# A change to a kernel

A Trainium2 kernel in Tile. Each change is traced through the code before it is run; then its result is given, and at the end why.

## The reference

~~~python
import numpy as np
import jax
import jax.numpy as jnp
def _softmax(x, axis=-1):
    return jax.nn.softmax(x, axis=axis)
def _gelu(x):
    return jax.nn.gelu(x, approximate=True)
def _silu(x):
    return jax.nn.silu(x)
def _sigmoid(x):
    return jax.nn.sigmoid(x)
def _layernorm(x, axis=-1, eps=1e-05):
    m = jnp.mean(x, axis=axis, keepdims=True)
    v = jnp.var(x, axis=axis, keepdims=True)
    return (x - m) / jnp.sqrt(v + eps)
def _scatter_add(tgt, idx, src, axis=0):
    return tgt.at[idx].add(src)
def _segment_sum(src, seg, n):
    return jax.ops.segment_sum(src, seg, n)
kernel_name = 'mk_xattn_seq_d1_seqx_r4_088bf2'
def setup_inputs(seed: int=0):
    np.random.seed(seed)
    _w = jnp.asarray
    def _rec_inputs():
        import jax
        import jax.numpy as jnp
        _rk = jax.random.key(seed)
        x = -0.000719 + 1.001 * jax.random.normal(jax.random.fold_in(_rk, 1), (8, 112, 320), jnp.float32)
        _lenS = 112 - jax.random.randint(jax.random.fold_in(_rk, 7), (8,), 0, max(1, 112 // 4) + 1, jnp.int32)
        _lenS2 = 375 - jax.random.randint(jax.random.fold_in(_rk, 8), (8,), 0, max(1, 375 // 4) + 1, jnp.int32)
        _ctx_2048P = jax.random.normal(jax.random.fold_in(_rk, 11), (8, 16, 512), jnp.float32)
        _ctx_2048c = jax.random.dirichlet(jax.random.fold_in(_rk, 511), 0.3 * jnp.ones((16,), jnp.float32), (8, 375))
        _ctx_2048t = jnp.einsum('bsk,bkd->bsd', _ctx_2048c, _ctx_2048P)
        _ctx_2048t = _ctx_2048t * jax.lax.rsqrt(jnp.mean(jnp.square(_ctx_2048t)) + 1e-12) * 0.953939
        ctx_2048 = 0.00257118 + 0.99863 * (_ctx_2048t + 0.3 * jax.random.normal(jax.random.fold_in(_rk, 611), (8, 375, 512), jnp.float32))
        fside_S_0 = jax.random.uniform(jax.random.fold_in(_rk, 12), (112,), jnp.float32, 0.0, 0.999706)
        return (x, ctx_2048, fside_S_0)
    x, ctx_2048, fside_S_0 = _rec_inputs()
    def _L0_xattn_setup():
        import jax, jax.numpy as jnp
        import numpy as np
        HEADS = 20
        NUM_TOKENS = 4
        IP_SCALE = 1.0
        SEM_SCALE = 0.5
        RESCALE = 1.0
        EPS = 1e-12
        def _l2norm(x, axis=-1):
            n = jnp.sqrt(jnp.sum(x * x, axis=axis, keepdims=True))
            return x / jnp.maximum(n, EPS)
        key = jax.random.key(seed)
        ks = jax.random.split(key, 10)
        B, S, C = (2, 256, 320)
        T, E = (81, 512)
        inp = {'hidden_states': jax.random.normal(ks[0], (B, S, C), jnp.float32), 'encoder_hidden_states': jax.random.normal(ks[1], (B, T, E), jnp.float32), 'spatial_mask': jax.random.uniform(ks[2], (S,), jnp.float32), 'W_q': jax.random.normal(ks[3], (C, C), jnp.float32) * C ** (-0.5), 'W_k': jax.random.normal(ks[4], (E, C), jnp.float32) * E ** (-0.5), 'W_v': jax.random.normal(ks[5], (E, C), jnp.float32) * E ** (-0.5), 'W_k_ip': jax.random.normal(ks[6], (E, C), jnp.float32) * E ** (-0.5), 'W_v_ip': jax.random.normal(ks[7], (E, C), jnp.float32) * E ** (-0.5), 'W_out': jax.random.normal(ks[8], (C, C), jnp.float32) * C ** (-0.5), 'b_out': jnp.zeros((C,), jnp.float32)}
        return inp
    _L0_xattn_all = _L0_xattn_setup()
    _L0_xattn_in = {k: v for k, v in _L0_xattn_all.items() if k in ('W_q', 'W_k', 'W_v', 'W_k_ip', 'W_v_ip', 'W_out', 'b_out')}
    del _L0_xattn_all
    return {'x': x, 'ctx_2048': ctx_2048, 'fside_S_0': fside_S_0, 'L0_xattn_W_q': _L0_xattn_in['W_q'], 'L0_xattn_W_k': _L0_xattn_in['W_k'], 'L0_xattn_W_v': _L0_xattn_in['W_v'], 'L0_xattn_W_k_ip': _L0_xattn_in['W_k_ip'], 'L0_xattn_W_v_ip': _L0_xattn_in['W_v_ip'], 'L0_xattn_W_out': _L0_xattn_in['W_out'], 'L0_xattn_b_out': _L0_xattn_in['b_out']}
def reference(x, ctx_2048, fside_S_0, L0_xattn_W_q, L0_xattn_W_k, L0_xattn_W_v, L0_xattn_W_k_ip, L0_xattn_W_v_ip, L0_xattn_W_out, L0_xattn_b_out):
    import jax
    import jax.numpy as jnp
    def _L0_xattn_ref(hidden_states, encoder_hidden_states, spatial_mask, W_q, W_k, W_v, W_k_ip, W_v_ip, W_out, b_out):
        import jax, jax.numpy as jnp
        import numpy as np
        HEADS = 20
        NUM_TOKENS = 4
        IP_SCALE = 1.0
        SEM_SCALE = 0.5
        RESCALE = 1.0
        EPS = 1e-12
        def _l2norm(x, axis=-1):
            n = jnp.sqrt(jnp.sum(x * x, axis=axis, keepdims=True))
            return x / jnp.maximum(n, EPS)
        B, S, C = hidden_states.shape
        H = HEADS
        Dh = C // H
        attn_scale = Dh ** (-0.5)
        residual = hidden_states
        text_ehs = encoder_hidden_states[:, :-NUM_TOKENS]
        ip_ehs = encoder_hidden_states[:, -NUM_TOKENS:]
        def heads(x):
            return x.reshape(B, -1, H, Dh).transpose(0, 2, 1, 3)
        q = heads(hidden_states @ W_q)
        k_t = heads(text_ehs @ W_k)
        v_t = heads(text_ehs @ W_v)
        scores_t = jnp.einsum('bhsd,bhtd->bhst', q, k_t) * attn_scale
        probs_t = jax.nn.softmax(scores_t, axis=-1)
        text_out = jnp.einsum('bhst,bhtd->bhsd', probs_t, v_t)
        text_out = text_out.transpose(0, 2, 1, 3).reshape(B, S, C)
        k_ip = heads(ip_ehs @ W_k_ip)
        v_ip = heads(ip_ehs @ W_v_ip)
        attn_scores = jnp.einsum('bhsd,bhnd->bhsn', q, k_ip) * attn_scale
        qsem = jnp.einsum('bhst,bte->bhse', probs_t, text_ehs)
        qsem = _l2norm(qsem)
        ip_n = _l2norm(ip_ehs)
        sem = jnp.einsum('bhse,bne->bhsn', qsem, ip_n)
        sem = jax.lax.stop_gradient(sem)
        fused = attn_scores + SEM_SCALE * sem
        probs_ip = jax.nn.softmax(fused, axis=-1)
        probs_ip = probs_ip * spatial_mask[None, None, :, None]
        ip_out = jnp.einsum('bhsn,bhnd->bhsd', probs_ip, v_ip)
        ip_out = ip_out.transpose(0, 2, 1, 3).reshape(B, S, C)
        out = text_out + IP_SCALE * ip_out
        out = out @ W_out + b_out
        out = out + residual
        return out / RESCALE
    x = _L0_xattn_ref(x, ctx_2048, fside_S_0, L0_xattn_W_q, L0_xattn_W_k, L0_xattn_W_v, L0_xattn_W_k_ip, L0_xattn_W_v_ip, L0_xattn_W_out, L0_xattn_b_out)
    return x
_drawn_inputs = setup_inputs
def setup_inputs(seed=0):
    import zlib
    import numpy as np
    out = dict(_drawn_inputs(seed))
    spreads = {'L0_xattn_b_out': (0.0, 0.1)}
    factors = {}
    for name, (base, spread) in spreads.items():
        noise = np.random.default_rng([zlib.crc32(name.encode()), seed]).standard_normal(out[name].shape)
        drawn = base * np.exp(spread * noise) if base else spread * noise
        out[name] = jnp.asarray(drawn.astype(out[name].dtype))
    for name, factor in factors.items():
        out[name] = (out[name] * factor).astype(out[name].dtype)
    return out
~~~

## The kernel

This version passes the check below. Parts that the changes do not touch are left out, as marked.

~~~python
from contextlib import ExitStack
import concourse.bass as bass
import concourse.tile as tile
from concourse import mybir
from concourse.masks import make_identity
from concourse._compat import with_exitstack
F32 = mybir.dt.float32
AF = mybir.ActivationFunctionType
ALU = mybir.AluOpType
AX = mybir.AxisListType
HEADS = 20
NIP = 4
SEM_SCALE = 0.5
EPS = 1e-12
@with_exitstack
def kernel_body(
    ctx: ExitStack,
    tc: tile.TileContext,
    x: bass.AP,
    ehs: bass.AP,
    smask: bass.AP,
    w_q: bass.AP,
# ... lines 23 to 29 left out
):
    nc = tc.nc
    P = 128
    B, S, C = x.shape
    T, E = ehs.shape[1:]
    H = HEADS
    D = C // H
    TT = T - NIP
    NT = (T + P - 1) // P
    TP = NT * P
    NE = E // P
    HC = P // D
    NC = (C + P - 1) // P
    CP = NC * P
    FULL = C // P
    REST = C - FULL * P
    RG = 32
    HN = H * NIP
    KH = (TT + 1) // 2
    VW = NIP + 1 + D
    UW = TT + VW
    UV = UW - D
    SCALE = D ** -0.5
    N = B * NIP
    LEAD = 2
    GROUP = 4
    NG = H // GROUP
    BLK = TP // RG
    QN = P // RG
    WC = [UW - c * P for c in range(NT)]
    GCOL = [sum(WC[:c]) for c in range(NT + 1)]
    GW = GCOL[NT]
    UCOL = QN * GW
    assert (H, D, NC, NT, P) == (20, 16, 3, 3, 128) and RG == 2 * D
    DEAL = ((0, 1, 2, 3), (3, 1, 2, 0), (2, 3, 0, 1))
    def dealt(b, c):
        return DEAL[c] if b > 0 else DEAL[0]
    groups = [[i * HC + 2 * a + r for a in range(GROUP)] for i in range(2) for r in range(2)]
    groups.append([2 * HC + 2 * (a % 2) + a // 2 for a in range(GROUP)])
    const = ctx.enter_context(tc.tile_pool(name="const", bufs=1))
    io = ctx.enter_context(tc.tile_pool(name="io", bufs=2))
    work = ctx.enter_context(tc.tile_pool(name="work", bufs=2))
    small = ctx.enter_context(tc.tile_pool(name="small", bufs=3))
    dram = ctx.enter_context(tc.tile_pool(name="dram", bufs=2, space=bass.MemoryType.DRAM))
    ps_qd = ctx.enter_context(tc.tile_pool(name="ps_qd", bufs=4, space=bass.MemoryType.PSUM))
    ps_sc = ctx.enter_context(tc.tile_pool(name="ps_sc", bufs=2, space=bass.MemoryType.PSUM))
    ps_mm = ctx.enter_context(tc.tile_pool(name="ps_mm", bufs=2, space=bass.MemoryType.PSUM))
    turn = []
    pools = {"mm": ps_mm, "sc": ps_sc, "qd": ps_qd}
    def bank(name, spare=False):
        tag = turn.pop(0) if turn else "sc" if spare else "mm"
        return pools[tag].tile([P, 512], F32, tag=tag, name=name)
# ... lines 82 to 85 left out
    x_sb = const.tile([S, B, C], F32, tag="x_sb", name="x_sb")
    XW = C // QN
    x_in = const.tile([P, 2 * S // RG, NC * RG], F32, tag="x_in", name="x_in")
    wq_sb = const.tile([P, NC, CP], F32, tag="wq_sb", name="wq_sb")
    wk_sb = const.tile([P, NE, C], F32, tag="wk_sb", name="wk_sb")
    wv_sb = const.tile([P, NE, C], F32, tag="wv_sb", name="wv_sb")
    wip = work.tile([P, UCOL], F32, tag="u", name="wip")
    wkip_sb = wip[:, : NE * C].rearrange("p (e f) -> p e f", f=C)
    wvip_sb = wip[:, NE * C : 2 * NE * C].rearrange("p (e f) -> p e f", f=C)
    wo_sb = const.tile([P, NC, C], F32, tag="wo_sb", name="wo_sb")
    CH = C // 2
    wvt = const.tile([P, 4, 2, CH], F32, tag="wvt", name="wvt")
    early = wvt.rearrange("p i k f -> p (i k f)")[:N, : 2 * E].rearrange("p (i f) -> p i f", f=E)
    ip_sb = early[:, 0]
    sm_sb = const.tile([S, 1], F32, tag="sm_sb", name="sm_sb")
    bias_sb = const.tile([S, C], F32, tag="bias_sb", name="bias_sb")
    def load_channels(eng, t, w):
        eng.dma_start(t[:, :FULL, :C], w[: FULL * P, :].rearrange("(i p) f -> p i f", p=P))
        eng.dma_start(t[:REST, FULL, :C], w[FULL * P :, :])
    def load_embed(eng, t, w):
        eng.dma_start(t[:, :, :C], w.rearrange("(p e) f -> p e f", e=NE))
    def chunk(t, e):
        return t.rearrange("t (p e) -> t e p", e=NE)[:, e, :]
    def load_ctx(b):
        ct = io.tile([P, NT, E], F32, tag="ct", name=f"ct_{b}")
# ... lines 111 to 134 left out
    wv_in = work.tile([P, BLK, P], F32, tag="xgT", name="wv_in")
# ... lines 136 to 138 left out
    def blocks_of(bs):
        t0, n = bs[0] * S, -(-len(bs) * S // RG)
        return min(t0, B * S - n * RG), n
    def load_turned(eng, bs):
        t0, n = blocks_of(bs)
        rows = x.rearrange("b s c -> (b s) c")[t0 : t0 + n * RG, :]
        for q in range(QN):
            eng.dma_start(
                x_in[q * RG : (q + 1) * RG, :n, :XW],
                rows[:, q * XW : (q + 1) * XW].rearrange("(j i) c -> i j c", i=RG),
            )
    ident = const.tile([P, P], F32, tag="ident", name="ident")
# ... lines 151 to 155 left out
    loaded[1] = load_ctx(1)
    def load_query_weights(eng, quadrants):
        for q in quadrants:
            w = w_q[q * XW : (q + 1) * XW, :]
            own = slice(q * RG, (q + 1) * RG)
            eng.dma_start(
                wq_sb[own, :FULL, :C], w[: FULL * RG, :].rearrange("(i c) f -> c i f", c=RG)
            )
            last = XW - FULL * RG
            eng.dma_start(wq_sb[q * RG : q * RG + last, FULL, :C], w[FULL * RG :, :])
    half = const.tile([P, NT, P], F32, tag="half", name="half")
    def halves(c):
        nc.gpsimd.memset(half[:, c, :], 1.0)
        for p, q in enumerate(DEAL[c]):
            nc.gpsimd.memset(half[p * RG : (p + 1) * RG, c, q * RG : (q + 1) * RG], 0.5)
    halves(0)
    waker = const.tile([P, P], F32, tag="waker", name="waker")
    nc.vector.memset(waker, 1.0)
    hmask = const.tile([P, HC], F32, tag="hmask", name="hmask")
# ... lines 175 to 178 left out
    emask = const.tile([P, 2], F32, tag="emask", name="emask")
# ... lines 180 to 182 left out
    ug = const.tile([P, GCOL[NT]], F32, tag="ug", name="ug")
# ... lines 184 to 186 left out
    NX = 2
    x_ring = []
    for i in range(NX):
        xt = const.tile([P, QN, TP], F32, tag=f"xg_{i}", name=f"xg_{i}")
# ... lines 191 to 193 left out
    for i in range(2):
        attn_ring.append(const.tile([S, CP], F32, tag=f"attn_{i}", name=f"attn_{i}"))
    def more_constants():
        halves(1)
        halves(2)
        nc.gpsimd.memset(wo_sb[REST:, FULL, :], 0.0)
        for at in attn_ring:
            nc.gpsimd.memset(at[:, C:], 0.0)
    ipT = const.tile([P, NE, N], F32, tag="ipT", name="ipT")
    ipnT = const.tile([P, NE, N], F32, tag="ipnT", name="ipnT")
    kip = const.tile([P, NC, N], F32, tag="kip", name="kip")
    kipb = const.tile([P, NC, HC, NIP], F32, tag="kipb", name="kipb")
    vipd = dram.tile([N, C], F32, tag="vipd", name="vipd", bufs=1)
    vipx = dram.tile([H, NIP, C], F32, tag="vipx", name="vipx", bufs=1)
    def order_values():
        wv_by = wv_sb[:, :, :C].rearrange("p e (a g d) -> p e a g d", g=NG, d=D)
        for i in range(FULL):
            nc.vector.tensor_copy(
                wv_by[:, :, :, 2 * i : 2 * i + 2, :],
                wv_in[:, :, i * P : (i + 1) * P].rearrange("p e (a r d) -> p e a r d", r=2, d=D),
            )
        last = wv_in[:, :, FULL * P :].rearrange("p e (u v d) -> p e u v d", v=2, d=D)
        for v in range(2):
            nc.vector.tensor_copy(wv_by[:, :, 2 * v : 2 * v + 2, 2 * FULL, :], last[:, :, :, v, :])
    parts = [slice(n * C // 2, (n + 1) * C // 2) for n in range(2)]
    def normalised_prompts():
        sq = early[:, 1]
        ss = small.tile([N, 1], F32, tag="ipss", name="ipss", bufs=1)
# ... lines 222 to 226 left out
        rn = small.tile([N, 1], F32, tag="iprn", name="iprn", bufs=1)
        yield
        ipn = early[:, 1]
        def turned_prompts(src, dst, n):
            ps = bank(f"ps_ipT{n}", spare=True)
            for e in range(NE):
                nc.tensor.transpose(
                    ps[:, e * N : (e + 1) * N], chunk(src, e), ident[:N, :N]
                )
            nc.vector.tensor_copy(
                dst, ps[:, : NE * N].rearrange("p (e n) -> p e n", n=N)
            )
# ... lines 239 to 245 left out
    def prompt_projections():
        ps = bank("ps_kv")
# ... lines 248 to 258 left out
        kv = work.tile([P, CP], F32, tag="vip", name="kv", bufs=1)
# ... lines 260 to 264 left out
        ps = bank("ps_kipT")
# ... lines 266 to 282 left out
    def load_inputs(b0, b1):
        nc.gpsimd.dma_start(x_sb[:, b0:b1, :], x[b0:b1].rearrange("b s c -> s b c"))
    queries = {}
    inputs_turned = {}
    def turned_inputs(bs, i0=0, i1=NC):
        t0, n = blocks_of(bs)
        if bs[0] not in inputs_turned:
            inputs_turned[bs[0]] = work.tile(
                [P, NC, 2 * S], F32, tag="xT", name=f"xT_{bs[0]}", bufs=1
            )
        xT = inputs_turned[bs[0]]
        nc.vector.transpose(
            xT[:, i0:i1, : n * RG].rearrange("p i (j r) -> p j i r", r=RG),
            x_in[:, :n, i0 * RG : i1 * RG].rearrange("p j (i c) -> p j i c", c=RG),
        )
    def project_queries(bs):
        n = len(bs)
        at = bs[0] * S - blocks_of(bs)[0]
        xT = inputs_turned.pop(bs[0])[:, :, at : at + n * S]
        qm = work.tile([P, NC, 2, 2 * S], F32, tag="qm", name=f"qm_{bs[0]}", bufs=2)
        qT = const.tile([P, NC, S], F32, tag="qT", name="qT") if bs[0] == 0 else None
# ... lines 304 to 343 left out
    st = {}
    def load_next(b):
        if 2 <= b < B:
            loaded[b] = load_ctx(b)
    def begin(b):
        s = st[b] = dict(ct=loaded.pop(b))
        s["ctxT"] = work.tile([P, NE, TP], F32, tag="ctxT", name=f"ctxT_{b}")
        if b == 0:
            nc.gpsimd.memset(s["ctxT"][:, :, T:], 0.0)
        s["kT"] = work.tile([P, NC, T], F32, tag="kT", name=f"kT_{b}")
        s["vd"] = dram.tile([TP, C], F32, tag="vd", name=f"vd_{b}")
        s["u"] = work.tile([P, UCOL], F32, tag="u", name=f"u_{b}")
        s["vr"] = work.tile([P, BLK, NG, D], F32, tag="vr", name=f"vr_{b}")
        s["ipl"] = work.tile([S, H, NIP], F32, tag="ipl", name=f"ipl_{b}")
        s["ss"] = work.tile([S, H], F32, tag="ss", name=f"ss_{b}")
        s["pvs"] = work.tile([S, H, VW], F32, tag="pvs", name=f"pvs_{b}")
        if b < B - 1:
            s["vip"] = work.tile([S, NIP, H, D], F32, tag="vipb", name=f"vip_{b}")
    def region(b, c):
        u = st[b]["u"].rearrange("p (q w) -> p q w", w=GW)
        return u[:, :, GCOL[c] : GCOL[c + 1]]
    def prompts_behind(b):
        nc.gpsimd.tensor_copy(
            st[b]["ctxT"][:, :, TT:T], ipnT[:, :, b * NIP : (b + 1) * NIP]
        )
# ... lines 369 to 371 left out
        ct, ctxT = s["ct"], s["ctxT"]
# ... lines 373 to 399 left out
    def awake(n, end=False):
        ps = bank(f"ps_w_{n}", spare=not end)
        for _ in range(n):
            nc.tensor.matmul(ps[:, :P], waker, waker, start=True, stop=True)
    def first_gram():
        ctxT = st[0]["ctxT"]
        banks = []
        for c in range(NT):
            banks.append(ps_qd.tile([P, 512], F32, tag="qd", name=f"ps_g_0_{c}"))
# ... lines 409 to 424 left out
    def doubled(ps, c, h, deal=()):
        t0 = c * P
        k = min(P, TT - t0)
        g = ug[:, GCOL[c] : GCOL[c] + T - t0]
        common = (QN - 1) * RG if deal else 0
        nc.scalar.mul(g[:, common:], ps[:, common : T - t0], 2.0)
        for p, q in enumerate(deal):
            if q < QN - 1:
                own = slice(p * RG, (p + 1) * RG)
                nc.scalar.mul(g[own, q * RG : common], ps[own, q * RG : common], 2.0)
        nc.gpsimd.tensor_tensor(g[:, :k], g[:, :k], half[:, h, :k], ALU.mult)
    def left_out(b, c):
        return c == 0 or b > 1 and b % 2 == 1
    def gram(b):
        ctxT = st[b]["ctxT"]
        for c in range(NT):
# ... lines 441 to 453 left out
            yield
    def gram_to_groups(b, blocks, eng=nc.sync):
        for q in blocks:
            for a in range(GROUP):
                eng.dma_start(
                    st[b]["u"][a * RG : (a + 1) * RG, q * GW : (q + 1) * GW],
                    ug[q * RG : (q + 1) * RG, :],
                )
    def prompt_keys(b):
        nc.gpsimd.tensor_copy(st[b]["kT"][:, :, TT:], kip[:, :, b * NIP : (b + 1) * NIP])
# ... lines 464 to 499 left out
    def values(b):
        s = st[b]
        s["vext"] = work.tile([P, NT, C], F32, tag="vext", name=f"vext_{b}", bufs=1)
        ctxT, vext = s["ctxT"], s["vext"]
# ... lines 504 to 521 left out
    LO, HI = slice(0, 2), slice(2, 4)
    EARLY, LATE = slice(0, CH), slice(CH, C)
    def weight_sums():
        b11, b12 = wv_sb[:, LO, EARLY], wv_sb[:, LO, LATE]
        b21, b22 = wv_sb[:, HI, EARLY], wv_sb[:, HI, LATE]
        t1, t2, t3, t4 = (wvt[:, i] for i in range(4))
        nc.gpsimd.tensor_tensor(t1, b12, b11, ALU.subtract)
        nc.gpsimd.tensor_tensor(t3, b22, b12, ALU.subtract)
        nc.gpsimd.tensor_tensor(t2, b22, t1, ALU.subtract)
        nc.gpsimd.tensor_tensor(t4, b21, t2, ALU.subtract)
    def token_sums(b):
        x = st[b]["ctxT"]
        a11, a12 = x[:, LO, :P], x[:, HI, :P]
        a21, a22 = x[:, LO, P : 2 * P], x[:, HI, P : 2 * P]
        sums = work.tile([P, 4, 2, P], F32, tag="xs", name=f"xs_{b}", bufs=1)
        st[b]["xs"] = sums
        s1, s2, s3, s4 = (sums[:, i] for i in range(4))
        nc.gpsimd.tensor_tensor(s1, a21, a22, ALU.add)
        nc.gpsimd.tensor_tensor(s2, s1, a11, ALU.subtract)
        nc.gpsimd.tensor_tensor(s3, a11, a21, ALU.subtract)
        nc.gpsimd.tensor_tensor(s4, a12, s2, ALU.subtract)
    def two_chunks(b):
# ... lines 544 to 551 left out
        p1, p5, p6, p7 = (
            work.tile([P, CH], F32, tag=f"v{n}", name=f"v{n}_{b}", bufs=1) for n in (1, 5, 6, 7)
# ... lines 554 to 556 left out
        def times(a, t, to):
            ps = bank(f"ps_vs_{b}")
            for k in range(2):
                nc.tensor.matmul(ps[:, :CH], a[:, k], t[:, k], start=(k == 0), stop=(k == 1))
            nc.scalar.copy(to, ps[:, :CH])
        def plus(to, one, other):
            nc.gpsimd.tensor_tensor(to, one, other, ALU.add)
# ... lines 564 to 576 left out
        plus(c21, c21, p7)
    def values_to_dram(b, eng, c0=0, c1=NT):
        s = st[b]
        if b == 0:
# ... lines 581 to 585 left out
        for c in range(c0, c1):
            q = 0
            while q < QN:
                p, n = DEAL[c].index(q), 1
                while q + n < QN and p + n < QN and DEAL[c][p + n] == q + n:
                    n += 1
                to = c * P + p * RG
                eng.dma_start(
                    s["vd"][to : to + n * RG], s["vext"][q * RG : (q + n) * RG, c, :C]
                )
                q += n
    def values_to_groups(b, c0=0, c1=NT):
        s = st[b]
        w = NG * D
        for a in range(GROUP):
            nc.sync.dma_start(
                s["vr"][a * RG : (a + 1) * RG, c0 * QN : c1 * QN].rearrange(
                    "p j g d -> p j (g d)"
                ),
                s["vd"][c0 * P : c1 * P, a * w : (a + 1) * w].rearrange("(j i) x -> i j x", i=RG),
            )
    def prompt_values(b):
        nc.sync.dma_start(
            st[b]["vip"].rearrange("p n h d -> p (n h d)"),
            vipd[b * NIP : (b + 1) * NIP, :].rearrange("n c -> (n c)").partition_broadcast(S),
        )
    def prompt_values_by_head():
        nc.sync.dma_start(
            vipx,
            vipd[N - NIP :, :].unsqueeze(0).to_broadcast([H, NIP, C]),
        )
    def load_prompt_values_by_head():
        t = io.tile([P, NT, E], F32, tag="ct", name="bd")
        st[B - 1]["xb"] = t[:S, 2, :C]
        bd = t[:HN, 0, :CP]
        nc.sync.dma_start(bd[:, :C], vipx.rearrange("h n c -> (h n) c"))
        return bd
    def own_channels(bd):
        nc.gpsimd.memset(bd[:, C:], 0.0)
        v = bd[:, :C].rearrange("p (h d) -> p h d", d=D)
        for sign, base in ((1, 0), (-1, NIP - 1)):
            nc.gpsimd.affine_select(
# ... lines 628 to 635 left out
    def placed(b, g, chunks=range(NT)):
        s = st[b]
        for c in chunks:
            nc.gpsimd.tensor_copy(
                region(b, c)[:, :, UV - c * P :], s["vr"][:, c * QN : (c + 1) * QN, g, :]
            )
    def prompt_logits(b):
        s = st[b]
        qT = queries[b][0]
        ps = bank(f"ps_ip_{b}")
        for i in range(NC):
            hn = min(HC, H - i * HC)
            nc.tensor.matmul(
                ps[:S, i * HC * NIP : (i * HC + hn) * NIP],
                qT[:, i, :],
                kipb[:, i, :hn, :],
                start=True,
                stop=True,
            )
        nc.scalar.copy(s["ipl"], ps[:S, :HN].rearrange("p (h n) -> p h n", n=NIP))
        yield
    def scores(b, g, a, early=False, ps=None):
        s = st[b]
        _, qm, j = queries[b]
        i, r = g // 2, g % 2
        if early and (g + a // 2) % 2:
            ps = ps_qd.tile([P, 512], F32, tag="qd", name=f"ps_s_{b}_{g}_{a}")
        elif ps is None:
            ps = ps_sc.tile([P, 512], F32, tag="sc", name=f"ps_s_{b}_{g}_{a}")
        w = T if b > 0 else TT
        if i == FULL:
            r = a // 2
        nc.tensor.matmul(
            ps[:S, :w],
            qm[a * RG : (a + 1) * RG, i, r, j * S : (j + 1) * S],
            s["kT"][a * RG : (a + 1) * RG, i, :w],
            start=True,
            stop=True,
        )
        s["sc", g, a] = ps
    def probabilities(b, g, a):
        s = st[b]
        ps = s.pop(("sc", g, a))
        nmx = small.tile([S, 1], F32, tag="nmx", name=f"nmx_{b}_{g}_{a}", bufs=8)
        nc.vector.tensor_reduce(nmx, ps[:S, :TT], AX.X, ALU.max, negate=True)
        if ("p", g) not in s:
            s["p", g] = work.tile([S, GROUP, TT], F32, tag="p", name=f"p_{b}_{g}", bufs=4)
        p = s["p", g][:, a, :]
        nc.scalar.activation(p, ps[:S, :TT], AF.Exp, bias=nmx)
        if b > 0:
            nc.scalar.copy(s["ipl"][:, groups[g][a], :], ps[:S, TT:T])
        xg = x_ring[(b * NG + g) % NX]
        rows = xg[a * RG : a * RG + S // QN, :, :TT]
        eng = nc.scalar if (b, g, a) == (B - 1, NG - 1, GROUP - 1) else nc.sync
        eng.dma_start(rows, p)
    def transposed(b, g, j0=0, j1=BLK):
        xg = x_ring[(b * NG + g) % NX]
        if j1 < j0 + 1:
            return
        if ("xT", g) not in st[b]:
            st[b]["xT", g] = work.tile([P, BLK, P], F32, tag="xgT", name=f"xgT_{b}_{g}")
        xT = st[b]["xT", g]
        n = BLK // (2 if b == B - 1 or (b, g) == (0, 0) or j1 - j0 < BLK else 1)
        for j in range(j0, j1, n):
            nc.vector.transpose(
                xT[:, j : j + n].rearrange("p j (k q) -> p q j k", q=QN),
                xg[:, :, j * RG : (j + n) * RG].rearrange("p q (j k) -> p q j k", k=RG),
            )
    def product(b, g, j, heads):
        s = st[b]
        xT = s["xT", g]
        banks = s["qd", g]
        c, q = j // QN, j % QN
        p = dealt(b, c).index(q)
        for a in heads:
            nc.tensor.matmul(
                banks[a][:S, j * RG : UW],
                xT[a * RG : (a + 1) * RG, j, :S],
                region(b, c)[a * RG : (a + 1) * RG, p, q * RG :],
                start=(j == 0),
                stop=(j == BLK - 1),
            )
    def products_in(b, g, tags):
        st[b]["qd", g] = [
            pools[tag].tile([P, 512], F32, tag=tag, name=f"ps_qd_{b}_{g}_{a}")
            for a, tag in enumerate(tags)
        ]
    def multiplied(b, g):
        turned_round = b == B - 1 and g % 2 and g < NG - 1
        products_in(b, g, ("mm", "mm", "sc", "sc") if turned_round else ("qd",) * GROUP)
        for j in range(BLK):
            product(b, g, j, range(GROUP))
            yield
        del st[b]["xT", g]
    def value_sums(b, g, a0=0, a1=GROUP):
        s = st[b]
        for h, ps in list(zip(groups[g], s["qd", g]))[a0:a1]:
            nc.scalar.copy(s["pvs"][:, h, :], ps[:S, TT:UW])
    def shared(b, g, n):
        s = st[b]
        some = list(enumerate(zip(groups[g], s["qd", g])))[:n]
        t = work.tile([P, NE, TP], F32, tag="ctxT", name=f"shared_{b}_{g}")
        prods = [t[:S, a, :TT] for a, _ in some]
        p = s["p", g]
        for a, (h, ps) in some:
            nc.scalar.copy(s["pvs"][:, h, :], ps[:S, TT:UW])
            nc.scalar.copy(prods[a], ps[:S, :TT])
        yield
        for a, _ in some:
            nc.gpsimd.tensor_tensor(prods[a], prods[a], p[:, a, :], ALU.mult)
        yield
        for a, (h, _) in some:
            nc.scalar.activation(prods[a], prods[a], AF.Copy, accum_out=s["ss"][:, h : h + 1])
            yield
    def reduced(b, g, a0=0, a1=GROUP):
        s = st[b]
        for a, (h, ps) in list(enumerate(zip(groups[g], s["qd", g])))[a0:a1]:
            p = s["p", g][:, a, :]
            nc.vector.tensor_tensor_reduce(
                out=p,
                in0=ps[:S, :TT],
                in1=p,
                scale=1.0,
                scalar=0.0,
                op0=ALU.mult,
                op1=ALU.add,
                accum_out=s["ss"][:, h : h + 1],
            )
        if a1 == GROUP:
            del s["p", g]
    def with_bias(b):
        nc.gpsimd.tensor_tensor(st[b]["xb"], x_sb[:, b, :], bias_sb, ALU.add)
    def finish(b):
        s = st[b]
        eng = nc.gpsimd
        def sm(name):
            return small.tile([S, H], F32, tag=name, name=f"{name}_{b}", bufs=1)
        def sm4(name):
            return small.tile([S, H, NIP], F32, tag=name, name=f"{name}_{b}", bufs=1)
        def over_ip(t):
            return t.unsqueeze(2).to_broadcast([S, H, NIP])
        pvs = s["pvs"]
        z = pvs[:, :, NIP]
        z2 = sm("z2")
        nc.vector.scalar_tensor_tensor(z2, z, EPS * EPS, z, ALU.mult, ALU.mult)
        rn = sm("rn")
        nc.vector.tensor_tensor(rn, s["ss"], z2, ALU.max)
        zr = sm("zr")
        attn = attn_ring[b % 2]
        ah = attn[:, :C].rearrange("p (h d) -> p h d", d=D)
        def divided():
            eng.tensor_tensor(
                ah, pvs[:, :, NIP + 1 :], zr.unsqueeze(2).to_broadcast([S, H, D]), ALU.mult
            )
        yield
# ... lines 791 to 795 left out
        if "xb" not in s:
            s["xb"] = work.tile([S, C], F32, tag="xb", name=f"xb_{b}", bufs=1)
# ... lines 798 to 800 left out
        fu = sm4("fu")
        nc.vector.tensor_tensor(fu, pvs[:, :, :NIP], over_ip(rn), ALU.mult)
        nc.vector.scalar_tensor_tensor(fu, fu, SEM_SCALE, s["ipl"], ALU.mult, ALU.add)
        mx = sm("mx")
        nc.vector.tensor_reduce(mx, fu, AX.X, ALU.max)
# ... lines 806 to 810 left out
        sx = sm("sx")
        nc.vector.tensor_reduce(sx, ex, AX.X, ALU.add)
        rx = sm("rx")
        nc.vector.reciprocal(rx, sx)
        w = sm4("w")
        nc.vector.scalar_tensor_tensor(w, ex, sm_sb, over_ip(rx), ALU.mult, ALU.mult)
        yield
        wv = s["vip"]
        by = w.rearrange("p h n -> p n h").unsqueeze(3).to_broadcast([S, NIP, H, D])
        for some in (slice(0, 2), slice(2, 4)) if b == B - 2 else (slice(0, NIP),):
            eng.tensor_tensor(wv[:, some], wv[:, some], by[:, some], ALU.mult)
            if some.stop < NIP:
                yield
        eng.tensor_tensor(wv[:, :2], wv[:, :2], wv[:, 2:], ALU.add)
        for i in range(2):
            if b == B - 2:
                yield
            eng.tensor_tensor(ah, ah, wv[:, i], ALU.add)
        yield
        ps = bank(f"ps_a_{b}", spare=True)
        for i in range(NC):
            nc.tensor.transpose(
                ps[:, i * S : (i + 1) * S], attn[:, i * P : (i + 1) * P], ident[:S, :S]
            )
        aT = work.tile([P, NC, S], F32, tag="aT", name=f"aT_{b}")
        nc.scalar.copy(aT, ps[:, : NC * S].rearrange("p (i s) -> p i s", s=S))
        yield
        ps = bank(f"ps_o_{b}", spare=b == B - 2)
        for i in range(NC):
            nc.tensor.matmul(
                ps[:S, :C], aT[:, i, :], wo_sb[:, i, :], start=(i == 0), stop=(i == NC - 1)
            )
        yield
        ob = work.tile([S, C], F32, tag="ob", name=f"ob_{b}", bufs=1)
        nc.vector.tensor_tensor(ob, ps[:S, :C], s["xb"], ALU.add)
        yield
        nc.sync.dma_start(out[b], ob)
        del st[b]
        yield
    def ending(b, bd):
        s = st[b]
        eng = nc.gpsimd
        h0 = FULL * HC
        def sm(name):
            return small.tile([S, H], F32, tag=name, name=f"{name}_{b}", bufs=1)
        def sm4(name):
            return small.tile([S, H, NIP], F32, tag=name, name=f"{name}_{b}", bufs=1)
        def over_ip(t):
            return t.unsqueeze(2).to_broadcast([S, H, NIP])
        pvs = s["pvs"]
        z = pvs[:, :, NIP]
        zr = sm("zr")
        attn = attn_ring[b % 2]
        def divided(part):
            n = part.stop - part.start
            eng.tensor_tensor(
                attn[:, :C].rearrange("p (h d) -> p h d", d=D)[:, part],
                pvs[:, part, NIP + 1 :],
                zr[:, part].unsqueeze(2).to_broadcast([S, n, D]),
                ALU.mult,
            )
        nc.vector.reciprocal(zr[:, :h0], z[:, :h0])
        divided(slice(0, h0))
        ps = bank("ps_bT", spare=True)
        for i in range(NC):
            nc.tensor.transpose(
                ps[:, i * HN : (i + 1) * HN], bd[:HN, i * P : (i + 1) * P], ident[:HN, :HN]
            )
        yield
        bT = work.tile([P, NC, 2 * S], F32, tag="xT", name="bT", bufs=1)[:, :, :HN]
        nc.scalar.copy(bT, ps[:, : NC * HN].rearrange("p (i k) -> p i k", k=HN))
        yield
        z2, rn = sm("z2"), sm("rn")
        eng.tensor_tensor(z2, z, z, ALU.mult)
        yield
        ps_bw = bank("ps_bw")
        for i in range(NC):
            own = slice(i * RG, min((i + 1) * RG, HN))
            nc.tensor.matmul(
                ps_bw[own, :C], bT[:, i, own], wo_sb[:, i, :], start=True, stop=True
            )
        aT = work.tile([P, NC, S], F32, tag="aT", name=f"aT_{b}")
        def turned_attention(chunks):
            ps = bank(f"ps_a_{b}_{chunks.start}")
            for i in chunks:
                nc.tensor.transpose(
                    ps[:, i * S : (i + 1) * S], attn[:, i * P : (i + 1) * P], ident[:S, :S]
                )
            at = slice(chunks.start, chunks.stop)
            nc.scalar.copy(
                aT[:, at],
                ps[:, at.start * S : at.stop * S].rearrange("p (i s) -> p i s", s=S),
            )
        turned_attention(range(FULL))
        bw = work.tile([S, NIP, H, D], F32, tag="vipb", name="bw")
        bw = bw.rearrange("p n h d -> p n (h d)")[:HN, 0, :]
        yield
        ps_o = [bank(f"ps_o_{b}_0", spare=True)]
        ps_o.append(ps_qd.tile([P, 512], F32, tag="qd", name=f"ps_o_{b}_1"))
        def projected(chunks):
            for ps, part in zip(ps_o, parts):
                for i in chunks:
                    nc.tensor.matmul(
                        ps[:S, : C // 2],
                        aT[:, i, :],
                        wo_sb[:, i, part],
                        start=(ps is ps_o[0] and i == 0),
                        stop=False,
                    )
        nc.tensor.matmul(
            ps_o[1][:S, : C // 2], ident[:S, :S], s["xb"][:, parts[1]], start=True, stop=False
        )
        projected(range(FULL))
        nc.vector.scalar_tensor_tensor(rn, z2, EPS * EPS, s["ss"], ALU.mult, ALU.max)
        nc.scalar.activation(rn, rn, AF.Sqrt)
        nc.scalar.preload_act_table(AF.Exp)
        nc.vector.reciprocal(zr[:, h0:], z[:, h0:])
        divided(slice(h0, H))
        nc.vector.reciprocal(rn, rn)
        fu, ex, w = sm4("fu"), sm4("ex"), sm4("w")
        nc.vector.tensor_tensor(fu, pvs[:, :, :NIP], over_ip(rn), ALU.mult)
        nc.vector.scalar_tensor_tensor(fu, fu, SEM_SCALE, s["ipl"], ALU.mult, ALU.add)
        mx, sx, rx = sm("mx"), sm("sx"), sm("rx")
        nc.vector.tensor_reduce(mx, fu, AX.X, ALU.max)
        nc.vector.tensor_tensor(fu, fu, over_ip(mx), ALU.subtract)
        nc.scalar.activation(ex, fu, AF.Exp)
        turned_attention(range(FULL, NC))
        nc.scalar.copy(bw, ps_bw[:HN, :C])
        nc.vector.tensor_reduce(sx, ex, AX.X, ALU.add)
        nc.vector.reciprocal(rx, sx)
        nc.vector.scalar_tensor_tensor(w, ex, sm_sb, over_ip(rx), ALU.mult, ALU.mult)
        yield
        ps = bank(f"ps_wT_{b}")
        nc.tensor.transpose(ps[:HN, :S], w.rearrange("s h n -> s (h n)"), ident[:S, :S])
        wT = work.tile([P, NE, TP], F32, tag="ctxT", name=f"wT_{b}")[:, 0, :S]
        nc.scalar.copy(wT[:HN], ps[:HN, :S])
        projected(range(FULL, NC))
        for ps, part in zip(ps_o, parts):
            nc.tensor.matmul(ps[:S, : C // 2], wT[:HN], bw[:, part], start=False, stop=True)
        yield
        ob = work.tile([S, C], F32, tag="xb", name=f"ob_{b}", bufs=1)
        low, high = parts
        nc.vector.tensor_tensor(ob[:, low], ps_o[0][:S, : C // 2], s["xb"][:, low], ALU.add)
        nc.sync.dma_start(out[b, :, low], ob[:, low])
        nc.scalar.copy(ob[:, high], ps_o[1][:S, : C // 2])
        nc.scalar.dma_start(out[b, :, high], ob[:, high])
        del st[b]
        yield
    def drain(*gens):
        for gen in gens:
            for _ in gen:
                pass
    steps = [(b, g) for b in range(B) for g in range(NG)]
    gens = {}
    def run(key, make, pieces=1):
        if key not in gens:
            gens[key] = make()
        for _ in range(pieces):
            next(gens[key], None)
    prompts = normalised_prompts()
    context = transposed_context(0)
    products = first_gram()
    next(prompts)
    nc.scalar.preload_act_table(AF.Sqrt)
    awake(5)
    next(context)
    next(prompts)
    nc.scalar.preload_act_table(AF.Exp)
    load_query_weights(nc.gpsimd, range(1))
    next(context)
    next(products)
    next(prompts)
    next(context)
    next(products)
    order_values()
    turned_inputs(pairs[0])
# ... lines 987 to 989 left out
    drain(transposed_context(1))
    run(("v", 0), lambda: values(0))
    run(("v", 0), None, 2)
    values_to_dram(0, nc.scalar)
    nc.gpsimd.tensor_copy(wq_sb[:, :, C:], wq_sb[:, :, FULL * P : C])
    weight_sums()
    run(("q", 0), lambda: project_queries(pairs[0]))
    run(("k", 0), lambda: keys(0))
    run(("q", 0), None)
    values_to_groups(0)
    for a in range(GROUP):
        scores(0, 0, a, early=True)
        probabilities(0, 0, a)
    run(("q", 0), None)
    run(("k", 0), None)
    for a in range(GROUP):
        scores(0, 1, a, early=True)
        probabilities(0, 1, a)
    load_embed(nc.sync, wkip_sb, w_k_ip)
    load_embed(nc.sync, wvip_sb, w_v_ip)
    transposed(0, 0)
    placed(0, 0)
    run(("k", 0), None)
    load_turned(nc.gpsimd, pairs[1])
    more_constants()
    turn[:] = ["mm", "mm", "sc"]
    run(("g", 1), lambda: gram(1), NT)
    prologue.close()
    ctx.enter_context(
# ... lines 1019 to 1022 left out
    def f(b, pieces=1):
        if b >= 0:
            run(("f", b), lambda: finish(b), pieces)
    def k(b, pieces=1):
        run(("k", b), lambda: keys(b), pieces)
    def v(b, pieces=1):
        run(("v", b), lambda: values(b), pieces)
    def gr(b, pieces=1):
        run(("g", b), lambda: gram(b), pieces)
    def q(b, pieces=1):
        for bs in pairs:
            if bs[0] == b:
                run(("q", b), lambda: project_queries(bs), pieces)
    def turned(b, pieces=1):
        if LEAD <= b < B:
            run(("c", b), lambda: transposed_context(b), pieces)
    LOW, HIGH = (0, 1), (2, 3)
    def coming_scores(n, heads, tag):
        for a in heads:
            ps = pools[tag].tile([P, 512], F32, tag=tag, name=f"ps_s_{n}_{a}")
            scores(*steps[n], a, ps=ps)
    def coming_probabilities(n, heads):
        for a in heads:
            probabilities(*steps[n], a)
    def alone(n):
        for j, _ in enumerate(multiplied(*steps[n])):
            for at, heads, tag in ((0, HIGH, "sc"), (1, LOW, "mm")):
                if j == at:
                    coming_scores(n + LEAD, heads, tag)
                    coming_probabilities(n + LEAD, heads)
        transposed(*steps[n + 1])
    inputs = {5: (0, 2), 9: (2, 5), 19: (5, B)}
    late = (1, 5)
    def pair(n):
        one, two = steps[n], steps[n + 1]
        b, g = one
        tags = ("mm", "sc") if b % 2 and g == NG - 1 else ("sc", "mm")
        ends = (BLK - 2, BLK - 1)
        products_in(b, g, ("qd",) * GROUP)
# ... lines 1062 to 1108 left out
        for heads in (HIGH, LOW):
# ... lines 1110 to 1129 left out
    def behind(n):
# ... lines 1131 to 1133 left out
        def tr(i):
            if i < len(two):
                transposed(*two[i], 0, BLK // (1 + i))
# ... lines 1137 to 1183 left out
        elif b % 2 == 0 and nb < B - 1:
# ... lines 1185 to 1197 left out
            if b > 0:
                f(b - 1)
            if n + 1 not in late:
                tr(1)
            load_next(b + 3)
            f(b)
            prompt_values(b)
        elif b % 2 == 0:
            turn[:] = ["qd"] * 4 + ["mm"]
            q(nb, 2)
            f(b - 1)
# ... lines 1209 to 1214 left out
        elif g == 1:
            turn[:] = ["qd"] * 7 + ["sc", "mm", "mm"]
            gram_to_groups(nb, (2,))
            nc.scalar.preload_act_table(AF.Sqrt)
# ... lines 1219 to 1229 left out
            if b == B - 3:
                prompt_values_by_head()
        else:
            turn[:] = ["qd"] * 3 + ["sc"]
            load_turned(nc.gpsimd, pairs[(b + 3) // 2])
            v(nb)
# ... lines 1236 to 1242 left out
            values_to_groups(nb, 2)
        assert not turn, (b, g, turn)
    for n in range(0, len(steps) - NG, 2):
        if n:
            pair(n - 1)
        else:
            alone(n)
        b, g = steps[n]
        if not n:
            moved(b, g)
        if b % 2 == 0 and b > 0 and g == 2:
            turned_inputs(pairs[b // 2 + 1], FULL, NC)
        if n < len(steps) - NG - 1:
            value_sums(b, g)
            reduced(b, g)
        else:
            reduced(b, g)
            value_sums(b, g)
        placed(*steps[n + 1])
        behind(n)
        if (b, g) == (B - 2, 2):
            bd = load_prompt_values_by_head()
    b = B - 1
    before = ("f", b - 1)
    sums = iter(())
    def coming(g, heads):
        for a in heads:
            if g == 1:
                ps = ps_qd.tile([P, 512], F32, tag="qd", name=f"ps_s_{b}_{g + LEAD}_{a}")
            else:
                ps = bank(f"ps_s_{b}_{g + LEAD}_{a}", spare=a > 1)
            scores(b, g + LEAD, a, ps=ps)
            probabilities(b, g + LEAD, a)
# ... lines 1276 to 1280 left out
    for g in range(NG):
        if g == 1:
            run(("f", b - 2), None)
        for j, _ in enumerate(multiplied(b, g)):
            coming(g, places.get(g, {}).get(j, ()))
            if g == 0 and j == 2:
                transposed(b, g + 1)
            if g == 1 and j == 2:
                run(before, None)
                own_channels(bd)
                transposed(b, g + 1)
            if g == 1 and j == 4:
                last_keys(b, ps_qd.tile([P, 512], F32, tag="qd", name=f"ps_k_{b}_{FULL}"))
                run(before, None)
                placed(b, g + 1, (0,))
                next(sums)
            if g == 2 and j == 2:
                with_bias(b)
                transposed(b, g + 1, 0, BLK // 2)
                run(before, None)
                drain(held)
                transposed(b, g + 1, BLK // 2, BLK)
            if g == 3 and j == 0:
                next(sums)
            if g == 3 and j == 3:
                placed(b, g + 1, (0,))
                transposed(b, g + 1)
                drain(sums)
        if g == NG - 1:
            break
        n = (3, 3, 2, 0)[g]
        held, sums = sums, shared(b, g, n)
        value_sums(b, g, n)
        next(sums)
        if g == 3:
            nc.scalar.preload_act_table(AF.Sqrt)
        reduced(b, g, n)
        placed(b, g + 1, range(g % 2, NT))
        if g == 3:
            run(before, None, 2)
            next(sums)
        elif g == 2:
            drain(held)
            run(before, None)
        else:
            next(sums)
    drain(sums)
    last = ending(b, bd)
    run(before, None)
    next(last)
    value_sums(b, g, 1)
    next(last)
    reduced(b, g, 0, 1)
    value_sums(b, g, 0, 1)
    next(last)
    run(before, None)
    next(last)
    reduced(b, g, 1)
    run(before, None)
    next(last)
    run(before, None, 2)
    drain(last)
    drain(gens[before])
_INS = [
    "x",
    "ctx_2048",
    "fside_S_0",
# ... lines 1348 to 1355 left out
_OUTS = [((8, 112, 320), "float32")]
def kernel(**inputs):
# ... lines 1358 to 1364 left out
    for name in _INS:
        a = _np.ascontiguousarray(inputs[name])
        arrays[f"in_{name}_dram"] = a
        args.append(
            nc.dram_tensor(
# ... lines 1370 to 1372 left out
    for i, (shape, dtype) in enumerate(_OUTS):
        dt = _mybir.dt.from_np(_np.dtype(dtype))
        args.append(nc.dram_tensor(f"out_{i}_dram", shape, dt, kind="ExternalOutput").ap())
# ... lines 1376 to 1378 left out
    got = tuple(r.results[0][f"out_{i}_dram"] for i in range(len(_OUTS)))
    return got[0]
~~~

## The check

Each version is built for the chip and then run in the instruction-level simulator with its race detector on. The run must end, and the outputs must be finite and agree with the reference within bounds. A version can fail by a data race, a semaphore race, a deadlock, NaN or inf, wrong values, a read of memory that it has not written, or a refusal by the build. The simulator fills memory that was never written with NaN and refuses most reads of bytes that still belong to an earlier tile. Tile gives a tile its slot at its first write; tiles of one tag take their slots in the order in which the code first writes them, while other ready work may be reordered; a deadlock over slots is found when the kernel is built.

## Change 1, to the kernel above

~~~diff
--- before.py
+++ after.py
@@ -701,6 +701,9 @@
                 xT[:, j : j + n].rearrange("p j (k q) -> p q j k", q=QN),
                 xg[:, :, j * RG : (j + n) * RG].rearrange("p q (j k) -> p q j k", k=RG),
             )
+    CUT = (5, 7, 9, 10)
+    def in_two(b, g):
+        return (b, g) == (B - 1, NG - 1)
     def product(b, g, j, heads):
         s = st[b]
         xT = s["xT", g]
@@ -708,12 +711,16 @@
         c, q = j // QN, j % QN
         p = dealt(b, c).index(q)
         for a in heads:
+            cut = CUT[a] if in_two(b, g) else 0
+            if cut and j == cut:
+                tag = ("mm", "sc")[a // 2]
+                banks[a] = pools[tag].tile([P, 512], F32, tag=tag, name=f"ps_late_{a}")
             nc.tensor.matmul(
                 banks[a][:S, j * RG : UW],
                 xT[a * RG : (a + 1) * RG, j, :S],
                 region(b, c)[a * RG : (a + 1) * RG, p, q * RG :],
-                start=(j == 0),
-                stop=(j == BLK - 1),
+                start=(j in (0, cut)),
+                stop=(j in (cut - 1, BLK - 1)),
             )
     def products_in(b, g, tags):
         st[b]["qd", g] = [
@@ -763,6 +770,41 @@
             )
         if a1 == GROUP:
             del s["p", g]
+    def early_sums(b, g, heads):
+        s = st[b]
+        if "pve" not in s:
+            s["pve"] = small.tile([S, GROUP, VW], F32, tag="pve", name="pve", bufs=1)
+            s["pxe"] = work.tile([P, NE, TP], F32, tag="ctxT", name="pxe")[:S, :, :TT]
+        for a in heads:
+            h, ps = groups[g][a], s["qd", g][a]
+            nc.scalar.copy(s["pve"][:, h - FULL * HC, :], ps[:S, TT:UW])
+            nc.vector.tensor_tensor_reduce(
+                out=s["pxe"][:, a],
+                in0=ps[:S, :TT],
+                in1=s["p", g][:, a, :],
+                scale=1.0,
+                scalar=0.0,
+                op0=ALU.mult,
+                op1=ALU.add,
+                accum_out=s["ss"][:, h : h + 1],
+            )
+    def late_sums(b, g):
+        s = st[b]
+        for a in range(GROUP):
+            h, ps = groups[g][a], s["qd", g][a]
+            own = slice(CUT[a] * RG, TT)
+            p = s["p", g][:, a, own]
+            nc.vector.tensor_tensor_reduce(
+                out=p,
+                in0=ps[:S, own],
+                in1=p,
+                scale=1.0,
+                scalar=s["ss"][:, h : h + 1],
+                op0=ALU.mult,
+                op1=ALU.add,
+                accum_out=s["ss"][:, h : h + 1],
+            )
+        del s["p", g]
     def with_bias(b):
         nc.gpsimd.tensor_tensor(st[b]["xb"], x_sb[:, b, :], bias_sb, ALU.add)
     def finish(b):
@@ -819,7 +861,7 @@
         by = w.rearrange("p h n -> p n h").unsqueeze(3).to_broadcast([S, NIP, H, D])
         for some in (slice(0, 2), slice(2, 4)) if b == B - 2 else (slice(0, NIP),):
             eng.tensor_tensor(wv[:, some], wv[:, some], by[:, some], ALU.mult)
-            if some.stop < NIP:
+            if b == B - 2:
                 yield
         eng.tensor_tensor(wv[:, :2], wv[:, :2], wv[:, 2:], ALU.add)
         for i in range(2):
@@ -871,24 +913,19 @@
             )
         nc.vector.reciprocal(zr[:, :h0], z[:, :h0])
         divided(slice(0, h0))
-        ps = bank("ps_bT", spare=True)
+        yield
+        turn[:] = ["qd"] * 4 + ["mm"] * 2 + ["sc"] * 2 + ["qd"]
+        ps = bank("ps_bT")
         for i in range(NC):
             nc.tensor.transpose(
                 ps[:, i * HN : (i + 1) * HN], bd[:HN, i * P : (i + 1) * P], ident[:HN, :HN]
             )
-        yield
+        eng.tensor_tensor(pvs[:, h0:], pvs[:, h0:], s["pve"], ALU.add)
         bT = work.tile([P, NC, 2 * S], F32, tag="xT", name="bT", bufs=1)[:, :, :HN]
         nc.scalar.copy(bT, ps[:, : NC * HN].rearrange("p (i k) -> p i k", k=HN))
-        yield
         z2, rn = sm("z2"), sm("rn")
         eng.tensor_tensor(z2, z, z, ALU.mult)
         yield
-        ps_bw = bank("ps_bw")
-        for i in range(NC):
-            own = slice(i * RG, min((i + 1) * RG, HN))
-            nc.tensor.matmul(
-                ps_bw[own, :C], bT[:, i, own], wo_sb[:, i, :], start=True, stop=True
-            )
         aT = work.tile([P, NC, S], F32, tag="aT", name=f"aT_{b}")
         def turned_attention(chunks):
             ps = bank(f"ps_a_{b}_{chunks.start}")
@@ -902,11 +939,15 @@
                 ps[:, at.start * S : at.stop * S].rearrange("p (i s) -> p i s", s=S),
             )
         turned_attention(range(FULL))
+        ps_bw = bank("ps_bw")
+        for i in range(NC):
+            own = slice(i * RG, min((i + 1) * RG, HN))
+            nc.tensor.matmul(
+                ps_bw[own, :C], bT[:, i, own], wo_sb[:, i, :], start=True, stop=True
+            )
         bw = work.tile([S, NIP, H, D], F32, tag="vipb", name="bw")
         bw = bw.rearrange("p n h d -> p n (h d)")[:HN, 0, :]
-        yield
-        ps_o = [bank(f"ps_o_{b}_0", spare=True)]
-        ps_o.append(ps_qd.tile([P, 512], F32, tag="qd", name=f"ps_o_{b}_1"))
+        ps_o = [bank(f"ps_o_{b}_{n}") for n in range(2)]
         def projected(chunks):
             for ps, part in zip(ps_o, parts):
                 for i in chunks:
@@ -920,7 +961,6 @@
         nc.tensor.matmul(
             ps_o[1][:S, : C // 2], ident[:S, :S], s["xb"][:, parts[1]], start=True, stop=False
         )
-        projected(range(FULL))
         nc.vector.scalar_tensor_tensor(rn, z2, EPS * EPS, s["ss"], ALU.mult, ALU.max)
         nc.scalar.activation(rn, rn, AF.Sqrt)
         nc.scalar.preload_act_table(AF.Exp)
@@ -934,12 +974,13 @@
         nc.vector.tensor_reduce(mx, fu, AX.X, ALU.max)
         nc.vector.tensor_tensor(fu, fu, over_ip(mx), ALU.subtract)
         nc.scalar.activation(ex, fu, AF.Exp)
-        turned_attention(range(FULL, NC))
-        nc.scalar.copy(bw, ps_bw[:HN, :C])
         nc.vector.tensor_reduce(sx, ex, AX.X, ALU.add)
         nc.vector.reciprocal(rx, sx)
         nc.vector.scalar_tensor_tensor(w, ex, sm_sb, over_ip(rx), ALU.mult, ALU.mult)
         yield
+        projected(range(FULL))
+        turned_attention(range(FULL, NC))
+        nc.scalar.copy(bw, ps_bw[:HN, :C])
         ps = bank(f"ps_wT_{b}")
         nc.tensor.transpose(ps[:HN, :S], w.rearrange("s h n -> s (h n)"), ident[:S, :S])
         wT = work.tile([P, NE, TP], F32, tag="ctxT", name=f"wT_{b}")[:, 0, :S]
@@ -1306,6 +1347,12 @@
                 placed(b, g + 1, (0,))
                 transposed(b, g + 1)
                 drain(sums)
+            if g == 4 and j == CUT[0] - 1:
+                run(before, None)
+                last = ending(b, bd)
+                next(last)
+            if g == 4 and j + 1 in CUT:
+                early_sums(b, g, (CUT.index(j + 1),))
         if g == NG - 1:
             break
         n = (3, 3, 2, 0)[g]
@@ -1315,6 +1362,8 @@
         if g == 3:
             nc.scalar.preload_act_table(AF.Sqrt)
         reduced(b, g, n)
+        if g == 3:
+            run(before, None)
         placed(b, g + 1, range(g % 2, NT))
         if g == 3:
             run(before, None, 2)
@@ -1325,17 +1374,11 @@
         else:
             next(sums)
     drain(sums)
-    last = ending(b, bd)
-    run(before, None)
-    next(last)
-    value_sums(b, g, 1)
-    next(last)
-    reduced(b, g, 0, 1)
-    value_sums(b, g, 0, 1)
+    value_sums(b, g)
     next(last)
     run(before, None)
+    late_sums(b, g)
     next(last)
-    reduced(b, g, 1)
     run(before, None)
     next(last)
     run(before, None, 2)
~~~

### Trace

1. The hunks in order.
 - `CUT`, `in_two` and `product`: in round (7, 4), head slot a moves to a new PSUM tile `ps_late_{a}` at j == CUT[a], tags "mm", "mm", "sc", "sc". The start and stop tests change.
 - `early_sums`: new tiles `pve` (tag "pve", [112, 4, 21], bufs=1) and `pxe` (tag "ctxT"). It writes `ss`.
 - `late_sums`: reduces the late banks with `scalar=` and `accum_out=` on the same `ss` column.
 - `finish`: one more yield, only when b == 6.
 - `ending`: one new yield and three removed, `turn` set to nine tags, the `pve` addition, `ps_bw` after `turned_attention`, both `ps_o` from `bank`, and `projected` later.
 - Round loop: the first `next(last)` at j == 4, `early_sums` after j = 4, 6, 8, 9, and one more `run(before, None)` at g == 3.
 - Tail: `value_sums`, then `late_sums`, among fewer `next(last)` calls.

2. Constants: T = 375, TT = 371, VW = 21, UW = 392, BLK = 12, FULL = 2, HC = 8. `groups[4]` is [16, 18, 17, 19].

3. Does each accumulation group start and stop properly? For a = 0, cut = 5: j = 0 has start and writes columns 0:392, and j = 4 has stop. At j = 5 the new bank gets start on 160:392, and j = 11 stops it. For a = 3, cut = 10: the early bank runs j = 0..9, and the late bank starts on 320:392 at j = 10 and stops at 11. In every other round cut = 0, so start is `j in (0, 0)` and stop is `j in (-1, 11)`, as before. The Trainium skill's PSUM page says that `first_mm` clears the bits of the whole bank in the quadrants written. No other open group sits in those banks, so nothing is lost.

4. Are unwritten late columns read? `late_sums` takes `own = slice(CUT[a] * RG, TT)`: 160:371, 224:371, 288:371, 320:371. Each starts exactly where its late bank starts. `value_sums` reads 371:392, inside the columns that every late bank writes. Columns below the cut receive only j < cut rows, which the early bank holds. The sums are complete.

5. Does `early_sums` read the intended bank? The generator yields after `product(j)`. After j = 4, `CUT.index(5)` = 0 and the list still holds the old bank 0; the swap comes in product 5. Likewise a = 1 after j = 6, a = 2 after j = 8 and a = 3 after j = 9. `early_sums` writes its product into `pxe`, so `p` is intact when `late_sums` reads it. Its ACT copy and DVE reduction read one bank, and Tile serializes two engines on a bank.

6. Is `pve` fully written? `h - FULL * HC` gives 0, 2, 1, 3, all four rows of 21. `pvs[:, 16:]` comes from `value_sums(b, g)` just before the `next(last)` that adds `pve`. `z2` and the second `divided` follow the addition. The first segment, at j = 4, reads only heads 0..15, whose value copies were issued by the end of g = 3. No stale read here.

7. Does `late_sums` combine correctly? Early `accum_out` stores the partial sum from 0.0. Late gives that `[S, 1]` column as the initial value with op1 add, then overwrites it. If `scalar` is the start value of the reduction, the result is the total. The skill allows [P, 1] operands read per partition in general; it does not say how this instruction uses `scalar`. One instruction reads its scalar operand and writes the accumulator afterwards, and the RAW from the early accumulator is a tracked tile dependency. This is left as the residual risk.

8. Is there a slot cycle in "ctxT"? Bufs are 2. `shared_7_0` is drained as `held` in g == 2 j == 2, `shared_7_1` by `drain(held)` at the end of g = 2, and `shared_7_2` at g == 3 j == 3. `shared_7_3` has n = 0 and is never written. `pxe` is first written at g == 4 j == 4 and `wT` after `late_sums`, so older readers all precede them.

9. Do the "mm" and "sc" slots free before `ps_late`? `ps_qd_7_3` holds mm, mm, sc, sc, because g = 3 is a turned round. Its readers are `value_sums(b, g, 0)` and `reduced(b, g, 0)` at the end of g = 3. `ps_late_0` is first written at j = 5 of g = 4. That is clear. `places` is left out, so whether `coming` allocates there cannot be read; scores for g + 2 exist only for g up to 2.

10. Does `turn` fit? Nine tags: qd x4, mm x2, sc x2, qd. `ending` takes seven banks: bT, a_0, bw, o_0, o_1, a_2, wT. `finish(6)` takes two, `ps_a_6` and `ps_o_6`. The run calls for `before` are g1 j2, g1 j4, g2 j2, g2 end, g3 end (1 + 2) and g4 j4, making eight, then one, one and two.

11. `finish(6)` now has nine segments after the one ending at `w`, plus two visible before and any hidden yields. The old code has eleven run pieces. The new one has twelve. Lines 791 to 810 are partly left out, so it is an inference that the last run piece is the last segment. With it, `ps_a_6` is the ninth piece and `ps_o_6` the tenth.

12. The order is then bT qd, a_6 qd, a_7_0 qd, bw qd, o_0 mm, o_1 mm, o_6 sc, a_7_2 sc, wT qd. The first four replace `ps_qd_7_4_*`, all read by `early_sums`. The mm and sc ones follow `late_sums`. wT reuses the bT bank, whose copy was issued earlier. No tile waits on a reader behind its own writer.

13. Do single-buffer tags clash? `zr` is written at g4 j4; the `zr` use of `finish(6)` is in the hidden lines, but its `ah` additions, which need the quotient, are pieces seven and eight, at or before that point. `fu`, `ex`, `w` come after piece nine, beyond the use of `w` in pieces four and five. `ob` under "xb" follows `run(before, None, 2)`, which covers the `xb` read of `finish(6)`.

14. Does the moved `projected` keep its start? `ps_o[0]` starts at i = 0, and `ps_o[1]` starts with the identity matmul in the earlier segment. Both end at the `bw` matmul. `aT[:, :2]` and `aT[:, 2]` are copied before use, and `bw` is copied before its matmul. `next(last)` is called four times, and `ending` has five yields.

15. Space: `pve` holds 336 bytes per partition. The total cannot be formed from the printed lines, and the growth is small.

16. Weighing: no certain fault appears. The riskiest access is `scalar=s["ss"][:, h : h + 1]` in `late_sums`, closed as far as the code goes by the early `accum_out` on the same column. The bank order is closed by the count of nine tags. The forecast is that the version passes.

Verdict before the run: it passes the check (chance of passing: 77 in 100).

### Result

The version passed the check. It also gave the right result on a Trainium2 chip.

## Why change 1 passed

A near version gave wrong values:

~~~text
output 0 (8, 112, 320): relative error 2.568e-02 (under 2e-2 is asked for); farthest at (7, 88, 183): 0.13499973714351654 for -0.29309502243995667
~~~

From that version to this one:

~~~diff
--- before.py
+++ after.py
@@ -702,5 +702,5 @@
                 xg[:, :, j * RG : (j + n) * RG].rearrange("p q (j k) -> p q j k", k=RG),
             )
-    CUT = (5, 5, 6, 6)
+    CUT = (5, 7, 9, 10)
     def in_two(b, g):
         return (b, g) == (B - 1, NG - 1)
@@ -778,5 +778,5 @@
         for a in heads:
             h, ps = groups[g][a], s["qd", g][a]
-            nc.scalar.copy(s["pve"][:, a, :], ps[:S, TT:UW])
+            nc.scalar.copy(s["pve"][:, h - FULL * HC, :], ps[:S, TT:UW])
             nc.vector.tensor_tensor_reduce(
                 out=s["pxe"][:, a],
@@ -1352,7 +1352,6 @@
                 last = ending(b, bd)
                 next(last)
-                early_sums(b, g, (0, 1))
-            if g == 4 and j == CUT[2] - 1:
-                early_sums(b, g, (2, 3))
+            if g == 4 and j + 1 in CUT:
+                early_sums(b, g, (CUT.index(j + 1),))
         if g == NG - 1:
             break
~~~

The easiest place to break is the row of `pve` into which a head's early sums go. `groups[4]` is built as `2 * HC + 2 * (a % 2) + a // 2`, so slots 0 to 3 hold heads 16, 18, 17, 19. `value_sums` puts the late part at `s["pvs"][:, h, :]`, in head order, and `ending` adds the two with `pvs[:, h0:], pvs[:, h0:], s["pve"]`, row by row, with h0 = 16. The row must therefore be `h - FULL * HC`: 0, 2, 1, 3.

The near version wrote row `a`. Head 18's early sums were added to head 17 and the reverse, including the prompt products and the denominator column `NIP`. Heads 16 and 19 were right, and so was `ss`, which was indexed by `h`. All values were finite and every row was written, so only a comparison could show it: 2.568e-02 against 2e-2, farthest at batch 7, the only batch on this path. With its own `CUT` and calls the near version still read each early bank before its swap, so those edits do not explain the message; the row index does. The rule comes from the code: both terms of an elementwise addition must use one head order.

The trace in hindsight. The forecast was right. Step 6 came nearest to the deciding point: it worked out 0, 2, 1, 3 for `pve`, but asked only about coverage and stale reads; it did not compare the row order with that of `pvs` or name the swap that a slot index would cause. Step 7 left open how `scalar=` enters the reduction; the pass in the simulator and the right result on the chip settle that it gives the needed total here. Step 9 rested on the left-out `places`, and steps 11 and 13 on hidden lines of `finish`; the build and run met no slot cycle or clash there.

To carry over. When a sum is split into an early and a late part kept in separate buffers, check that both are indexed in the same order, above all where the slot order, here 16, 18, 17, 19, is a permutation of the head order.
